# A change to a kernel

A Trainium2 kernel in Tile for eight cores. Each change is traced through the code before it is run; then its result is given, and at the end why.

## The inputs

From the reference program:

~~~python
kernel_name = 'mk_conv_preact_d1_conv_nchw128_13a5b9'
~~~

The reference program's inputs, by name, type and shape, before any split over the cores:

~~~text
x: bfloat16 [2, 128, 256, 256]
L0_conv_D: bfloat16 [1, 128]
L0_conv_A_re0: bfloat16 [128, 64]
L0_conv_A_im0: bfloat16 [128, 64]
L0_conv_C_re0: bfloat16 [2, 128, 64]
L0_conv_C_im0: bfloat16 [2, 128, 64]
L0_conv_log_dt0: bfloat16 [128]
L0_conv_A_re1: bfloat16 [128, 64]
L0_conv_A_im1: bfloat16 [128, 64]
L0_conv_C_re1: bfloat16 [2, 128, 64]
L0_conv_C_im1: bfloat16 [2, 128, 64]
L0_conv_log_dt1: bfloat16 [128]
~~~

## The kernel

This version passes the check below.

~~~python
import math
import concourse.bass as bass
from concourse import mybir
from concourse.kernels.custom_comms.operand import get_peer_info
from concourse.libnrt import PhysicalAddress, logical_to_physical_core_id
BF = mybir.dt.bfloat16
F32 = mybir.dt.float32
I32 = mybir.dt.int32
A = mybir.AluOpType
ACTF = mybir.ActivationFunctionType
MAGIC = float(1.5 * 2**23)
PI2 = 2.0 * math.pi
S = 3
NCH = 8
FIRST = (1, 1, 2)
def input_shard_spec():
    ch = ("core_a", "core_b", "hbm")
    spec = {"x": (None, ch, None, None), "L0_conv_D": (None, ch)}
    for k in "01":
        spec["L0_conv_A_re" + k] = (ch, None)
        spec["L0_conv_A_im" + k] = (ch, None)
        spec["L0_conv_C_re" + k] = (None, ch, None)
        spec["L0_conv_C_im" + k] = (None, ch, None)
        spec["L0_conv_log_dt" + k] = (ch,)
    return spec
def pieces(k):
    sizes = FIRST if k == 0 else (4,)
    lo = 0
    for n in sizes:
        yield lo, lo + n
        lo += n
def rev(ap, start, count):
    return bass.AP(ap.tensor, ap.offset + start * ap.ap[1][0], [list(ap.ap[0]), [-ap.ap[1][0], count]])
def bc(ap, dims):
    return bass.AP(ap.tensor, ap.offset, [list(ap.ap[0])] + [list(d) for d in dims])
def kernel(tc, ins, outs):
    nc = tc.nc
    out = outs[0]
    ins = {n: h[tuple(slice(None) for _ in h.shape)] for n, h in ins.items()}
    x = ins["x"]
    ov = out.rearrange("b c (p q) w -> p b c (q w)", p=128)
    xv = x.rearrange("b c (p q) w -> p b c (q w)", p=128)
    with (
        tc.sbuf_pool(name="const", bufs=1) as cp,
        tc.sbuf_pool(name="prep", bufs=1) as pp,
        tc.sbuf_pool(name="work", bufs=3) as wp,
        tc.tile_pool(name="scr", bufs=1, space=bass.MemoryType.DRAM) as dp,
        tc.psum_pool(name="psp", bufs=1) as psp,
        tc.psum_pool(name="pst", bufs=2) as pst,
        tc.psum_pool(name="psw", bufs=1) as psw,
        tc.psum_pool(name="psz", bufs=2) as psz,
        tc.psum_pool(name="psy", bufs=2) as psy,
    ):
        X = [cp.tile([128, 4, 512], BF, name=f"X{k}") for k in range(NCH)]
        O = [cp.tile([128, 4, 512], BF, name=f"O{k}") for k in range(NCH)]
        R = cp.tile([128, 7, S, 4, 512], BF, name="R")
        V_, S_, P_, G_ = nc.vector, nc.scalar, nc.tensor, nc.gpsimd
        nf = len(FIRST)
        TG = [None] + [cp.tile([128, 8, 257], BF, name=f"TG{g}") for g in range(1, 4)]
        away = cp.tile([8, 512], BF, name="away")
        shared = tc.collective(
            replica_groups=[list(range(8))],
            shared_outs=[R[:]] + [t[:] for t in TG[1:] + [away]],
            sems=7 * (S + nf - 1) + S + 6,
        )
        cc = shared.__enter__()
        order = tc.manual_schedule(
            engines={
                mybir.EngineType.PE,
                mybir.EngineType.DVE,
                mybir.EngineType.Activation,
                mybir.EngineType.SP,
                mybir.EngineType.Pool,
            }
        )
        order.__enter__()
        S_.preload_act_table(ACTF.Exp)
        idle = cp.tile([128, 256], BF, name="idle")
        V_.memset(idle[:], 0.0)
        ident = cp.tile([64, 64], BF, name="ident")
        V_.memset(ident[:], 0.0)
        li = cp.tile([128, 40], I32, name="li")
        spare = psw.tile([128, 256], F32, name="spare")
        def warm(n):
            for _ in range(n):
                P_.matmul(spare[:], idle[:, 0:128], idle[:], start=True, stop=True)
        pA = cp.tile([16, 2, 2, 64], BF, name="pA")
        pC = cp.tile([32, 2, 2, 64], BF, name="pC")
        ldt = cp.tile([128, 2, 16], BF, name="ldt")
        Db = cp.tile([128, 16], BF, name="Db")
        def load_x(k, lo=0, hi=4, queue=nc.sync):
            g, b = k // 2, k % 2
            queue.dma_start(out=X[k][:, lo:hi], in_=xv[:, b, 4 * g + lo : 4 * g + hi])
        for k in range(2):
            nc.sync.dma_start(out=pA[:, 1, k], in_=ins[f"L0_conv_A_im{k}"])
            S_.dma_start(out=pA[:, 0, k], in_=ins[f"L0_conv_A_re{k}"])
        for k, queue in enumerate((nc.sync, G_)):
            queue.dma_start(out=ldt[:, k], in_=ins[f"L0_conv_log_dt{k}"].partition_broadcast(128))
        for j, k, queue in ((0, 0, S_), (1, 0, nc.sync), (0, 1, S_), (1, 1, G_)):
            queue.dma_start(
                out=pC[:, j, k], in_=ins[f"L0_conv_C_{'im' if j else 're'}{k}"].rearrange("d h n -> (d h) n")
            )
        G_.affine_select(
            out=ident[:], in_=ident[:], compare_op=A.not_equal, fill=1.0, base=0, pattern=[[-1, 64]], channel_multiplier=1
        )
        G_.iota(li[:, 0:8], pattern=[[32, 8]], base=0, channel_multiplier=0)
        G_.iota(li[:, 8:40], pattern=[[1, 32]], base=0, channel_multiplier=0)
        G_.dma_start(out=Db[:], in_=ins["L0_conv_D"].rearrange("o h -> (o h)").partition_broadcast(128))
        for k in range(5):
            load_x(k)
        power = cp.tile([128, 1], F32, name="power")
        V_.memset(power[:], -0.5)
        L = cp.tile([128, 40], F32, name="L")
        phi = cp.tile([128, 5], F32, name="phi")
        for half, vals in enumerate(((0.25, 0.5, 0.25, 0.25, 0.0), (0.5, -0.25, 0.0, 0.25, 0.0))):
            for j, v in enumerate(vals):
                V_.memset(phi[64 * half : 64 * half + 64, j : j + 1], v)
        ones = cp.tile([128, 128], F32, name="ones")
        V_.memset(ones[:], 1.0 / (128.0 * 2048.0))
        column = cp.tile([128, 1], BF, name="column")
        V_.memset(column[:], 1.0)
        V_.tensor_copy(L[:], li[:])
        PTA = pst.tile([128, 2, 4, 2, 4], F32, name="PTA", tag="tb")
        PTC = pst.tile([128, 4, 4, 2, 4], F32, name="PTC", tag="tb")
        halves = [slice(0, 64), slice(64, 128)]
        for rows in halves:
            for j in range(2):
                for k in range(2):
                    P_.matmul(PTA[rows, j, :, k, :], pA[:, j, k], ident[0:16, 0:16], start=True, stop=True)
        for rows in halves:
            for j in range(2):
                for k in range(2):
                    P_.matmul(PTC[rows, 2 * j : 2 * j + 2, :, k, :], pC[:, j, k], ident[0:32, 0:32], start=True, stop=True)
        warm(7)
        dt = cp.tile([128, 32], F32, name="dt")
        S_.activation(
            dt[:].rearrange("p (g k h) -> p k g h", g=4, k=2), ldt[:].rearrange("p k (g h) -> p k g h", g=4), ACTF.Exp
        )
        PA = cp.tile([128, 2, 32], F32, name="PA")
        PC = cp.tile([128, 4, 32], F32, name="PC")
        ar = cp.tile([128, 32], F32, name="ar")
        at = cp.tile([128, 32], F32, name="at")
        V_.tensor_copy(PA[:], PTA[:].rearrange("p j g k h -> p j (g k h)"))
        V_.tensor_tensor(ar[:], PA[:, 0], dt[:], A.mult)
        XE = [pp.tile([128, 8, 40], F32, name=f"xe{g}") for g in range(4)]
        SB = [pp.tile([128, 144 if g == 0 else 128], F32, name=f"sb{g}") for g in range(4)]
        SV = [pp.tile([128, 8, 32], F32, name=f"sv{g}") for g in range(4)]
        E1 = cp.tile([128, 32], F32, name="E1")
        S_.activation(E1[:], ar[:], ACTF.Exp)
        def amplitudes(g, engine):
            xl = XE[g]
            engine.tensor_tensor(xl[:], bc(ar[:, 8 * g :], [[1, 8], [0, 40]]), bc(L[:], [[0, 8], [1, 40]]), A.mult)
            S_.activation(xl[:], xl[:], ACTF.Exp)
        def phases(g):
            e8 = at[:, 8 * g :]
            n = 144 if g == 0 else 128
            ya = pp.tile([128, 8, 8], F32, name=f"ya{g}", tag="ya", bufs=2)
            ta = pp.tile([128, 144], F32, name=f"ta{g}", tag="ta", bufs=2)
            yb = pp.tile([128, 8, 32], F32, name=f"yb{g}", tag="yb", bufs=2)
            tv = yb[:].rearrange("p e b -> p (e b)")
            ra = pp.tile([128, 144], F32, name=f"ra{g}", tag="ra")
            rv = pp.tile([128, 256], F32, name=f"rv{g}", tag="rv")
            V_.tensor_tensor(ya[:], bc(e8, [[1, 8], [0, 8]]), bc(L[:], [[0, 8], [1, 8]]), A.mult)
            V_.tensor_tensor(yb[:], bc(e8, [[1, 8], [0, 32]]), bc(L[:, 8:40], [[0, 8], [1, 32]]), A.mult)
            V_.tensor_tensor(
                ta[:, 0:128].rearrange("p (v e a) -> p v e a", v=2, e=8),
                bc(ya[:], [[0, 2], [8, 8], [1, 8]]),
                bc(phi[:], [[1, 2], [0, 8], [0, 8]]),
                A.add,
            )
            if g == 0:
                one_step(ta[:, 128:144], 0, 8)
                V_.tensor_scalar(PC[:], PTC[:].rearrange("p j g k h -> p j (g k h)"), 2.0, None, A.mult)
            V_.tensor_scalar(tv, tv, phi[:, 2:3], None, A.add)
            V_.tensor_scalar(ra[:, 0:n], ta[:, 0:n], MAGIC, MAGIC, A.add, A.subtract)
            V_.tensor_scalar(rv[:], tv, MAGIC, MAGIC, A.add, A.subtract)
            V_.tensor_tensor(ra[:, 0:n], ta[:, 0:n], ra[:, 0:n], A.subtract)
            if g == 0:
                V_.reciprocal(inv[:, :, 0:8], inv[:, :, 0:8])
            V_.tensor_tensor(rv[:], tv, rv[:], A.subtract)
            S_.activation(SB[g][:], ra[:, 0:n], ACTF.Sin, scale=PI2)
            S_.activation(SV[g][:].rearrange("p e b -> p (e b)"), rv[:], ACTF.Sin, scale=PI2)
        def one_step(dst, lo, n):
            V_.tensor_tensor(
                dst.rearrange("p (v e) -> p v e", v=2),
                bc(at[:, lo:], [[0, 2], [1, n]]),
                bc(phi[:, 3:5], [[1, 2], [0, n]]),
                A.add,
            )
        V_.scalar_tensor_tensor(at[:], PA[:, 1], 1.0 / PI2, dt[:], A.mult, A.mult)
        amplitudes(0, G_)
        S_.preload_act_table(ACTF.Sin)
        def small(name, n=1):
            return cp.tile([128, n, 32], F32, name=name)
        sq, inv, wv, q1, q2, Gv = small("sq", 2), small("inv"), small("wv", 2), small("q1", 4), small("q2", 4), small("Gv", 4)
        ec, h1, h2 = sq, q1, q2
        K = small("K", 4)
        G_.tensor_tensor(sq[:], PA[:], PA[:], A.mult)
        G_.tensor_tensor(inv[:, 0], sq[:, 0], sq[:, 1], A.add)
        def ratios(lo, n):
            e = slice(lo, lo + n)
            G_.tensor_tensor(wv[:, :, e], PA[:, :, e], bc(inv[:, 0, lo:], [[0, 2], [1, n]]), A.mult)
            G_.tensor_tensor(q1[:, :, e], PC[:, :, e], bc(wv[:, 0, lo:], [[0, 4], [1, n]]), A.mult)
            G_.tensor_tensor(q2[:, :, e], PC[:, :, e], bc(wv[:, 1, lo:], [[0, 4], [1, n]]), A.mult)
            G_.tensor_tensor(Gv[:, 0:2, e], q1[:, 0:2, e], q2[:, 2:4, e], A.add)
            G_.tensor_tensor(Gv[:, 2:4, e], q1[:, 2:4, e], q2[:, 0:2, e], A.subtract)
        def step_factor(engine, lo, n, turn):
            e = slice(lo, lo + n)
            engine.tensor_tensor(
                ec[:, :, e], turn.rearrange("p (v e) -> p v e", v=2), bc(E1[:, lo:], [[0, 2], [1, n]]), A.mult
            )
            yield
            engine.tensor_scalar(ec[:, 0, e], ec[:, 0, e], 1.0, None, A.subtract)
            engine.tensor_tensor(h2[:, :, e], Gv[:, :, e], bc(ec[:, 1, lo:], [[0, 4], [1, n]]), A.mult)
            engine.tensor_tensor(h1[:, :, e], Gv[:, :, e], bc(ec[:, 0, lo:], [[0, 4], [1, n]]), A.mult)
            yield
            engine.tensor_tensor(K[:, 0:2, e], h1[:, 0:2, e], h2[:, 2:4, e], A.subtract)
            engine.tensor_tensor(K[:, 2:4, e], h1[:, 2:4, e], h2[:, 0:2, e], A.add)
            yield
        phases(0)
        ratios(0, 8)
        XN, ends = {}, {}
        def stats(k):
            g = k // 2
            mv = wp.tile([128, 2], F32, name=f"mv{k}", tag="mv")
            st = wp.tile([128, 4], F32, name=f"st{k}", tag="st")
            sc = wp.tile([128, 2, 4], F32, name=f"sc{k}", tag="sc")
            sp = psp.tile([128, 4], F32, name=f"sp{k}", tag="sp")
            XN[k] = wp.tile([128, 4, 512], BF, name=f"xn{k}", tag="xn", bufs=2)
            def squares():
                S_.activation(O[k][:], X[k][:], ACTF.Square, accum_out=mv[:, 1:2])
            def sums():
                for i in range(16):
                    c, w = divmod(i, 4)
                    P_.matmul(sp[:, 0:1], X[k][:, c, 128 * w : 128 * w + 128], column[:], start=i == 0, stop=i == 15)
                V_.tensor_copy(mv[:, 0:1], sp[:, 0:1])
            def total():
                P_.matmul(sp[:, 2:4], ones[:], mv[:], start=True, stop=True)
                V_.tensor_copy(st[:, 0:2], sp[:, 2:4])
                V_.tensor_tensor(st[:, 2:3], st[:, 0:1], st[:, 0:1], A.mult)
                V_.tensor_tensor(st[:, 3:4], st[:, 1:2], st[:, 2:3], A.subtract)
                V_.tensor_scalar(st[:, 3:4], st[:, 3:4], 0.0, 1e-5, A.max, A.add)
            def root():
                v, y, w = st[:, 3:4], st[:, 1:2], st[:, 2:3]
                if k < 2:
                    G_.tensor_tensor(y, v, power[:], A.pow)
                    return
                yi = y.bitcast(I32)
                V_.tensor_scalar(yi, v.bitcast(I32), 1, None, A.logical_shift_right)
                V_.tensor_scalar(yi, yi, -1, 0x5F3759DF, A.mult, A.add)
                for _ in range(3):
                    V_.scalar_tensor_tensor(w, y, v, y, A.mult, A.mult)
                    V_.tensor_scalar(w, w, -0.5, 1.5, A.mult, A.add)
                    V_.tensor_tensor(y, y, w, A.mult)
            def scales():
                V_.scalar_tensor_tensor(st[:, 2:3], st[:, 0:1], -1.0, st[:, 1:2], A.mult, A.mult)
                d4 = Db[:, 4 * g : 4 * g + 4]
                V_.tensor_scalar(sc[:, 0], d4, st[:, 1:2], 1.0, A.mult, A.add)
                V_.tensor_scalar(sc[:, 1], d4, st[:, 2:3], None, A.mult)
            def normal(c):
                cs = slice(c, c + 1) if k == 0 else slice(0, 4)
                V_.tensor_scalar(XN[k][:, cs], X[k][:, cs], st[:, 1:2], st[:, 2:3], A.mult, A.add)
            def skip(c):
                lo, hi = sc[:, 0, c : c + 1], sc[:, 1, c : c + 1]
                if k == 0:
                    V_.tensor_scalar(O[k][:, c], X[k][:, c], lo, hi, A.mult, A.add)
                    return
                S_.activation(O[k][:, c], X[k][:, c], ACTF.Identity, bias=hi, scale=lo)
            return dict(squares=squares, sums=sums, total=total, root=root, scales=scales, normal=normal, skip=skip)
        first = stats(0)
        first["squares"]()
        first["sums"]()
        def backwards(ap, n):
            return bass.AP(ap.tensor, ap.offset + n - 1, [list(ap.ap[0]), [-1, n]])
        KS = {}
        def taps(g):
            xe, sb, sv = XE[g], SB[g], SV[g]
            own = step_factor(V_, 0, 8, sb[:, 128:144]) if g == 0 else iter(())
            next(own, None)
            V_.tensor_tensor(
                sb[:, 0:128].rearrange("p (v e a) -> p v e a", v=2, e=8),
                sb[:, 0:128].rearrange("p (v e a) -> p v e a", v=2, e=8),
                bc(xe[:], [[0, 2], [40, 8], [1, 8]]),
                A.mult,
            )
            next(own, None)
            V_.tensor_tensor(sv[:], sv[:], xe[:, :, 8:40], A.mult)
            next(own, None)
            M = pp.tile([128, 2, 8, 8], F32, name=f"M{g}", tag="M", bufs=2)
            t = pp.tile([128, 2, 8, 8], F32, name=f"t{g}", tag="t", bufs=2)
            for c in range(2):
                for dst, part in ((M, 0), (t, 1)):
                    first, way = (7, -1) if c == 0 else (0, 1)
                    V_.tensor_tensor(
                        dst[:, c],
                        bc(K[:, 2 * part + c, 8 * g :], [[1, 8], [0, 8]]),
                        bc(sb[:, 64 * part + first :], [[8, 8], [way, 8]]),
                        A.mult,
                    )
            V_.tensor_tensor(M[:], M[:], t[:], A.add)
            yield
            KS[g] = pp.tile([8, 8, 2, 32], BF, name=f"ks{g}", tag="ks", bufs=2)
            kp = [pst.tile([8, 4, 2, 32], F32, name=f"kp{g}{v}", tag="tb") for v in range(2)]
            for e in range(8):
                P_.matmul(kp[e // 4][:, e % 4, 0], M[:, 0, e], backwards(sv[:, e], 32), start=True, stop=True)
                P_.matmul(kp[e // 4][:, e % 4, 1], M[:, 1, e], sv[:, e], start=True, stop=True)
            yield
            for v in range(2):
                S_.activation(KS[g][:].rearrange("a (h v) c b -> a v h c b", v=2)[:, v], kp[v][:], ACTF.Copy)
            yield
        T = {}
        def rows(scr, lo=0, n=4):
            return bass.AP(scr.tensor, scr.offset + 1024 * lo, [[2, 128], [512, 2 * n], [1, 257]])
        def flat(scr):
            return scr.rearrange("e (c a b) -> a e c b", c=2, a=8)
        def toeplitz(g):
            if g == 0:
                scr = dp.tile([8, 512], BF, name=f"scr{g}")
                nc.sync.dma_start(out=flat(scr[:]), in_=KS[g][:])
                yield
                for lo, n in ((0, 1), (1, 3)):
                    t = cp.tile([128, n, 2, 258], BF, name=f"T{g}{lo}")
                    for c in range(n):
                        T[4 * g + lo + c] = t[:, c, 0], t[:, c, 1]
                    nc.sync.dma_start(out=t[:].rearrange("p h v f -> p (h v) f")[:, :, 0:257], in_=rows(scr[:], lo, n))
                return
            scr = dp.tile([8, 512], BF, name=f"scr{g}")
            t = TG[g]
            for c in range(4):
                T[4 * g + c] = t[:, 2 * c], t[:, 2 * c + 1]
            spread = cp.tile([128, 8, 257], BF, name=f"spread{g}", tag="spread")
            there, back = cc.sems[7 * (S + nf - 1) + S + 2 * (g - 1) :][:2]
            for arm in tc.SwitchCoreId([mybir.EngineType.Pool, mybir.EngineType.SP], n=128):
                rank = arm.logical % 8
                base = arm.logical - rank
                def pa(r):
                    phys = logical_to_physical_core_id(base + r, arm.node_id_4, trn_type="TRN2")
                    return PhysicalAddress.from_phys(phys, node_id=arm.pa.node_id)
                def send(r, out, in_, sem):
                    to = get_peer_info(arm.pa, pa(r))
                    cc.remote_dma(
                        out,
                        in_,
                        remote_sem=sem,
                        pid=to.peer_pid,
                        routing_id=to.peer_routing_id,
                        dma_engine_mask=to.peer_dma_mask,
                    )
                def arrivals(r):
                    return get_peer_info(pa(r), arm.pa).peer_dma_mask.bit_count()
                if rank == 0:
                    send(g, away[:], KS[g][:].rearrange("a e c b -> a (e c b)"), there)
                    cc.wait_inc(back, arrivals(g), acquire=[t[:]])
                    continue
                G_.dma_start(out=flat(scr[:]), in_=KS[g][:])
                G_.dma_start(out=t[:], in_=rows(scr[:]))
                if rank == g:
                    cc.wait_inc(there, arrivals(0), acquire=[away[:]])
                    lent = dp.tile([8, 512], BF, name="lent")
                    G_.dma_start(out=flat(lent[:]), in_=away[:].rearrange("a (e c b) -> a e c b", e=8, c=2))
                    G_.dma_start(out=spread[:], in_=rows(lent[:]))
                    send(0, t[:].rearrange("p e f -> p (e f)"), spread[:].rearrange("p e f -> p (e f)"), back)
            yield
        def gather(k, which=range(nf)):
            def rsem(r, i):
                return cc.sems[(r - 1) * (S + nf - 1) + (k % S if i == 0 else S + i - 1)]
            credit = cc.sems[7 * (S + nf - 1) :][:S]
            b, g, s = k % 2, k // 2, k % S
            travel = [(i, lo, hi) for i, (lo, hi) in enumerate(pieces(k)) if i in which]
            def free(arm, pa, r, slot, **kw):
                to = get_peer_info(arm.pa, pa(r))
                cc.remote_sem_update(
                    credit[slot],
                    pid=to.peer_pid,
                    routing_id=to.peer_routing_id,
                    dma_engine_mask=to.peer_dma_mask & -to.peer_dma_mask,
                    **kw,
                )
            for arm in tc.SwitchCoreId([mybir.EngineType.Pool, mybir.EngineType.SP], n=128):
                rank = arm.logical % 8
                base = arm.logical - rank
                def pa(r):
                    phys = logical_to_physical_core_id(base + r, arm.node_id_4, trn_type="TRN2")
                    return PhysicalAddress.from_phys(phys, node_id=arm.pa.node_id)
                if rank == 0:
                    if k == 0 and 0 in which:
                        load_x(NCH - 1)
                        cc.wait_entry_barrier(synchronizes=[R[:]])
                    for i, lo, hi in travel:
                        nc.sync.dma_start(out=ov[:, b, 4 * g + lo : 4 * g + hi], in_=O[k][:, lo:hi])
                        for r in (1, 4, 5, 2, 6, 7, 3):
                            slot = R[:, r - 1, s, lo:hi]
                            n = get_peer_info(pa(r), arm.pa).peer_dma_mask.bit_count()
                            cc.wait_inc(rsem(r, i), n, acquire=[slot])
                            ch = 16 * r + 4 * g
                            nc.sync.dma_start(out=ov[:, b, ch + lo : ch + hi], in_=slot)
                    if 0 <= k - 1 < NCH - S:
                        free(arm, pa, 1, (k - 1) % S, release=[R[:, :, (k - 1) % S]])
                else:
                    to = get_peer_info(arm.pa, pa(0))
                    if k >= S:
                        cc.wait_inc(credit[s], 1, block_collective=True)
                        if rank == 1:
                            for r in range(2, 8):
                                free(arm, pa, r, s)
                    for i, lo, hi in travel:
                        cc.remote_dma(
                            R[:, rank - 1, s, lo:hi],
                            O[k][:, lo:hi],
                            remote_sem=rsem(rank, i),
                            pid=to.peer_pid,
                            routing_id=to.peer_routing_id,
                            dma_engine_mask=to.peer_dma_mask,
                        )
                    if k == 0 and 0 in which:
                        load_x(NCH - 1, queue=G_)
        def rows_pass(n):
            k, c = divmod(n, 4)
            t1, xi = T[4 * (k // 2) + c][0], XN[k][:, c]
            z = psz.tile([128, 2, 256], F32, name=f"z{n}", tag="z")
            for cq in range(2):
                for rq in range(2):
                    lhs = bass.AP(xi.tensor, xi.offset + 256 * rq + cq, [list(xi.ap[0]), [2, 128]])
                    P_.matmul(z[:, cq], lhs, rev(t1, 255 + rq, 256), start=rq == 0, stop=rq == 1)
            zs = wp.tile([128, 2, 256], BF, name=f"zs{n}", tag="zs")
            ends[2] = S_.activation(zs[:], z[:], ACTF.Copy)
            return zs
        def columns_pass(n, zs):
            k, c = divmod(n, 4)
            t2 = T[4 * (k // 2) + c][1]
            y = psy.tile([128, 2, 256], F32, name=f"y{n}", tag="y")
            for iq in range(2):
                for cq in range(2):
                    zi = zs[:, cq]
                    lhs = bass.AP(zi.tensor, zi.offset + iq, [list(zi.ap[0]), [2, 128]])
                    ends[1] = P_.matmul(y[:, iq], lhs, rev(t2, 255 + cq, 256), start=cq == 0, stop=cq == 1)
            ends[0] = V_.tensor_tensor(O[k][:, c], y[:].rearrange("p q w -> p (q w)"), O[k][:, c], A.add)
        def convs(k, between=None):
            held = None
            for c in range(4):
                n = 4 * k + c
                zs = rows_pass(n)
                if held:
                    columns_pass(*held)
                held = n, zs
                if n == 0:
                    columns_pass(*held)
                    held = None
                if between:
                    between(c)
            columns_pass(*held)
        warm(10)
        one = taps(0)
        next(one)
        rest = cp.tile([128, 2, 48], F32, name="rest")
        turn = cp.tile([128, 48], F32, name="turn")
        one_step(rest[:, 0], 8, 24)
        V_.tensor_scalar(rest[:, 1], rest[:, 0], MAGIC, MAGIC, A.add, A.subtract)
        V_.reciprocal(inv[:, :, 8:32], inv[:, :, 8:32])
        V_.tensor_tensor(rest[:, 1], rest[:, 0], rest[:, 1], A.subtract)
        next(one)
        next(one)
        S_.activation(turn[:], rest[:, 1], ACTF.Sin, scale=PI2)
        load = toeplitz(0)
        next(load)
        load_x(5)
        next(load, None)
        load_x(6)
        S_.preload_act_table(ACTF.Exp)
        for g in range(1, 4):
            amplitudes(g, G_)
        S_.preload_act_table(ACTF.Sin)
        ratios(8, 24)
        first["total"]()
        first["root"]()
        for _ in step_factor(G_, 8, 24, turn[:]):
            pass
        phases(1)
        warm(10)
        second = stats(1)
        second["sums"]()
        warm(16)
        first["scales"]()
        first["normal"](0)
        first["skip"](0)
        for c in range(1, 4):
            first["normal"](c)
        two = taps(1)
        next(two)
        def between(c):
            if c == 0:
                gather(0, (0,))
                second["squares"]()
                next(two)
                next(two)
                for i in range(1, 4):
                    first["skip"](i)
            if c == 1:
                second["total"]()
                second["root"]()
            if c == 2:
                gather(0, (1,))
                next(toeplitz(1))
                second["scales"]()
                second["normal"](0)
        convs(0, between)
        behind = [ends[j].ins for j in range(3)]
        gather(0, (2,))
        second["skip"](0)
        convs(1, lambda c: second["skip"](c + 1) if c < 3 else None)
        order.__exit__(None, None, None)
        with tc.issue_after(behind[0]), tc.issue_after(behind[1]), tc.issue_after(behind[2]):
            gather(1)
            for k in range(2, NCH):
                one = stats(k)
                for name in ("squares", "sums", "total", "root", "scales"):
                    one[name]()
                one["normal"](0)
                for c in range(4):
                    one["skip"](c)
                for g in (2,) if k == 2 else ():
                    phases(g)
                    for _ in taps(g):
                        pass
                    for _ in toeplitz(g):
                        pass
                convs(k)
                gather(k)
                for g in (3,) if k == 2 else ():
                    phases(g)
                    for _ in taps(g):
                        pass
                    for _ in toeplitz(g):
                        pass
        shared.__exit__(None, None, None)
~~~

## The check

Each version is built for the chip and then run in the instruction-level simulator with its race detector on. The run must end, and the outputs must be finite and agree with the reference within bounds. A version can fail by a data race, a semaphore race, a deadlock, NaN or inf, wrong values, a read of memory that it has not written, or a refusal by the build. The simulator fills memory that was never written with NaN and refuses most reads of bytes that still belong to an earlier tile. Tile gives a tile its slot at its first write; tiles of one tag take their slots in the order in which the code first writes them, while other ready work may be reordered; a deadlock over slots is found when the kernel is built.

## Change 1, to the kernel above

~~~diff
--- before.py
+++ after.py
@@ -308,27 +308,32 @@
             for v in range(2):
                 S_.activation(KS[g][:].rearrange("a (h v) c b -> a v h c b", v=2)[:, v], kp[v][:], ACTF.Copy)
             yield
-        T = {}
+        T, SCR = {}, {}
+        spread = cp.tile([128, 8, 257], BF, name="spread")
         def rows(scr, lo=0, n=4):
             return bass.AP(scr.tensor, scr.offset + 1024 * lo, [[2, 128], [512, 2 * n], [1, 257]])
         def flat(scr):
             return scr.rearrange("e (c a b) -> a e c b", c=2, a=8)
-        def toeplitz(g):
-            if g == 0:
-                scr = dp.tile([8, 512], BF, name=f"scr{g}")
-                nc.sync.dma_start(out=flat(scr[:]), in_=KS[g][:])
-                yield
-                for lo, n in ((0, 1), (1, 3)):
-                    t = cp.tile([128, n, 2, 258], BF, name=f"T{g}{lo}")
-                    for c in range(n):
-                        T[4 * g + lo + c] = t[:, c, 0], t[:, c, 1]
-                    nc.sync.dma_start(out=t[:].rearrange("p h v f -> p (h v) f")[:, :, 0:257], in_=rows(scr[:], lo, n))
-                return
+        def toeplitz0():
+            g = 0
             scr = dp.tile([8, 512], BF, name=f"scr{g}")
+            nc.sync.dma_start(out=flat(scr[:]), in_=KS[g][:])
+            yield
+            for lo, n in ((0, 1), (1, 3)):
+                t = cp.tile([128, n, 2, 258], BF, name=f"T{g}{lo}")
+                for c in range(n):
+                    T[4 * g + lo + c] = t[:, c, 0], t[:, c, 1]
+                nc.sync.dma_start(out=t[:].rearrange("p h v f -> p (h v) f")[:, :, 0:257], in_=rows(scr[:], lo, n))
+        def toeplitz(g, step=0):
             t = TG[g]
             for c in range(4):
                 T[4 * g + c] = t[:, 2 * c], t[:, 2 * c + 1]
-            spread = cp.tile([128, 8, 257], BF, name=f"spread{g}", tag="spread")
+            if step == 0:
+                SCR[g] = (
+                    dp.tile([8, 512], BF, name=f"scr{g}"),
+                    dp.tile([8, 512], BF, name=f"lent{g}"),
+                )
+            scr, lent = SCR[g]
             there, back = cc.sems[7 * (S + nf - 1) + S + 2 * (g - 1) :][:2]
             for arm in tc.SwitchCoreId([mybir.EngineType.Pool, mybir.EngineType.SP], n=128):
                 rank = arm.logical % 8
@@ -349,18 +354,19 @@
                 def arrivals(r):
                     return get_peer_info(pa(r), arm.pa).peer_dma_mask.bit_count()
                 if rank == 0:
-                    send(g, away[:], KS[g][:].rearrange("a e c b -> a (e c b)"), there)
-                    cc.wait_inc(back, arrivals(g), acquire=[t[:]])
-                    continue
-                G_.dma_start(out=flat(scr[:]), in_=KS[g][:])
-                G_.dma_start(out=t[:], in_=rows(scr[:]))
-                if rank == g:
-                    cc.wait_inc(there, arrivals(0), acquire=[away[:]])
-                    lent = dp.tile([8, 512], BF, name="lent")
-                    G_.dma_start(out=flat(lent[:]), in_=away[:].rearrange("a (e c b) -> a e c b", e=8, c=2))
-                    G_.dma_start(out=spread[:], in_=rows(lent[:]))
+                    if step == 0:
+                        send(g, away[:], KS[g][:].rearrange("a e c b -> a (e c b)"), there)
+                    else:
+                        cc.wait_inc(back, arrivals(g), acquire=[t[:]])
+                elif step == 0:
+                    nc.sync.dma_start(out=flat(scr[:]), in_=KS[g][:])
+                    nc.sync.dma_start(out=t[:], in_=rows(scr[:]))
+                    if rank == g:
+                        cc.wait_inc(there, arrivals(0), acquire=[away[:]])
+                        nc.sync.dma_start(out=flat(lent[:]), in_=away[:].rearrange("a (e c b) -> a e c b", e=8, c=2))
+                        nc.sync.dma_start(out=spread[:], in_=rows(lent[:]))
+                elif rank == g:
                     send(0, t[:].rearrange("p e f -> p (e f)"), spread[:].rearrange("p e f -> p (e f)"), back)
-            yield
         def gather(k, which=range(nf)):
             def rsem(r, i):
                 return cc.sems[(r - 1) * (S + nf - 1) + (k % S if i == 0 else S + i - 1)]
@@ -461,7 +467,7 @@
         next(one)
         next(one)
         S_.activation(turn[:], rest[:, 1], ACTF.Sin, scale=PI2)
-        load = toeplitz(0)
+        load = toeplitz0()
         next(load)
         load_x(5)
         next(load, None)
@@ -493,6 +499,7 @@
                 second["squares"]()
                 next(two)
                 next(two)
+                toeplitz(1)
                 for i in range(1, 4):
                     first["skip"](i)
             if c == 1:
@@ -500,12 +507,12 @@
                 second["root"]()
             if c == 2:
                 gather(0, (1,))
-                next(toeplitz(1))
                 second["scales"]()
                 second["normal"](0)
         convs(0, between)
         behind = [ends[j].ins for j in range(3)]
         gather(0, (2,))
+        toeplitz(1, 1)
         second["skip"](0)
         convs(1, lambda c: second["skip"](c + 1) if c < 3 else None)
         order.__exit__(None, None, None)
@@ -522,14 +529,14 @@
                     phases(g)
                     for _ in taps(g):
                         pass
-                    for _ in toeplitz(g):
-                        pass
+                    toeplitz(g)
                 convs(k)
                 gather(k)
                 for g in (3,) if k == 2 else ():
                     phases(g)
                     for _ in taps(g):
                         pass
-                    for _ in toeplitz(g):
-                        pass
+                    toeplitz(g)
+                if k in (3, 4):
+                    toeplitz(k - 1, 1)
         shared.__exit__(None, None, None)
~~~

### Trace

1. Hunks in order.
 - (a) `T = {}` becomes `T, SCR = {}, {}`. One `spread` tile `[128, 8, 257]` BF is made once in `cp`, replacing three tiles of tag `spread`. `toeplitz(0)` becomes the generator `toeplitz0`. `toeplitz(g, step=0)` becomes a plain function, with `scr{g}` and `lent{g}` kept in `SCR[g]`.
 - (b) The arms are split. Step 0 holds core 0's send into `away` and, elsewhere, the loads of `t` and `spread`, moved from `G_` to `nc.sync`. Step 1 holds core 0's `wait_inc(back, ...)` and rank g's return send.
 - (c) `load = toeplitz0()`.
 - (d) `toeplitz(1)` moves to `c == 0`; its call at `c == 2` goes; `toeplitz(1, 1)` follows `gather(0, (2,))`.
 - (e) In the late loop, `toeplitz(g)` runs for 2 and 3 at k == 2, and `toeplitz(k - 1, 1)` at k == 3 and 4.

2. Names and generators. `toeplitz0` keeps its `yield` between the scratch write and the two row loads, so `next(load)` writes `scr0` and `next(load, None)` loads T00 and T01. `toeplitz` has no `yield` left, so a plain call runs its body; no caller still iterates it. `SCR[g]` is set at step 0 and read at step 1. The calls in order are (1,0), (1,1), (2,0), (3,0), (2,1), (3,1), so every lookup finds its key. This closes.

3. Is `KS[1]` written before `toeplitz(1)` at its earlier place? `next(two)` runs once before `convs(0)`, stopping after the sum into M. At `c == 0` two more follow: the first issues the sixteen matmuls into `kp`, the second the two ACT copies into `KS[1]`. `toeplitz(1)` stands directly after them, so writer precedes reader in the text and Tile supplies the semaphore. The last `yield` of `two` is never passed, but nothing follows it.

4. Does core 0 read `TG[g]` before the return lands? On core 0 the only writer of `t` is the remote DMA, acquired at `cc.wait_inc(back, arrivals(g), acquire=[t[:]])`, now in step 1. `rows_pass` uses `T[4 * (k // 2) + c]`, so TG1 is first read at k=2, TG2 at k=4, TG3 at k=6. Step 1 for g=1 precedes `convs(1)`; for g=2 it follows `gather(3)` in iteration k=3; for g=3 it follows `gather(4)` in k=4. Each acquire is traced before the first reader: 1 before 2, 3 before 4, 4 before 6. No unwritten read on core 0.

5. Does one `spread` for three groups lose data? In text order the accesses are: write by arm 1 (1,0), read by arm 1 (1,1), write by arm 2 (2,0), write by arm 3 (3,0), read by arm 2 (2,1), read by arm 3 (3,1). The third write comes before the second read, which would overwrite on a single core. But the writes are under `if rank == g`, and each core has its own SBUF: core 2 runs only arm 2's write, core 3 only arm 3's. Core 2's send therefore reads its own load. The tile is never retired between write and read, as all six accesses name one tile.

6. That same tile orders the late blocks: (2,1) reads `spread` after (2,0) and (3,0) wrote it, so a switch block (2,1) that moves early cannot pass its own step 0. This matters for core 0, whose wait for `back` must not precede its send of `KS[2]`. The acquire of `t` in (2,1) also follows the writes of `t` by other arms in (2,0). How fine the builder tracks this between arms is not printed.

7. Could the cores deadlock? Sems: S=3, nf=3, so rsem uses 0..34, credit 35..37, and there/back 38..43 out of 44; each there/back pair belongs to one g, incremented and waited once.
 - g=1: rank 1 waits for `there` at `c == 0`. Core 0's send stands in the text after its own `gather(0, (0,))`, whose copies out of `R` on SP wait for piece 0 of ranks 1 to 7. Those pieces are sent in each rank's `gather(0, (0,))`, textually before its `toeplitz(1)`. No cycle, whichever of SP and Pool carries the wait.
 - Rank 1's pieces 1 and 2 may now sit behind the `there` wait, but core 0 waits for piece 1 only at `c == 2`, after its send.
 - `back`: core 0 waits after `gather(0, (2,))`; rank 1 sends after its own `gather(0, (2,))`, which needs only O[0].
 - g=2: core 0 waits after `gather(3)`. Rank 2's send follows its `gather(3)`, which wants credit[0]; core 0 frees slot 0 in `gather(1)` to rank 1, which forwards it in its own `gather(3)`. All earlier.
 - g=3: core 0 waits after `gather(4)`; credit[1] comes from core 0's `gather(2)`. Earlier also.

 One program text gives one block order on every core, and every wait names an increment from an earlier block or, for `back`, from another core's arm of the same block. Closed.

8. Are the moved DMAs legal on SP? All are BF to BF without accumulate, so the Trainium skill's page on DMA puts no such copy on GpSimd only. `flat(scr[:])` and `rows(scr[:])` go through `nc.sync` in `toeplitz0` in the same forms. `rows(lent[:])` gives 128 × 8 runs of 257 elements, 1024 runs over 16 engines, far under 65,535. The source repeats elements, the destination does not. `away[:]` becomes an 8-partition source with later dims inside its row: 8·2·32 = 512 elements, matching `flat(lent[:])`.

9. DRAM order on SP. `t` reads `scr` just after the write on the same queue. The DMA page of the Trainium skill says that the same queue does not order two DMAs; the completion semaphore does. `scr` and `lent` are Tile tiles, so Tile traces read-after-write and puts that wait. `rows` builds its AP from `scr.tensor` and `scr.offset`, the traced tensor itself. The reads from `away` have `acquire=[away[:]]` in front, so the switch of queue leaves them ordered behind arrival.

10. What else shares SP under the manual order? On ranks 1 to 7, `load_x(5)` and `load_x(6)` stand before, and `load_x(NCH - 1, queue=G_)` is on Pool. The printed later work on their SP does not feed `KS[1]`, so a stall at `there` holds nothing it needs. On Pool, `second["root"]` at `c == 1` follows; it feeds `normal` for k=1, which is not a condition of core 0's first send.

11. Reuse of other slots. `ks` has two buffers: KS[2] takes KS[0]'s slot and KS[3] takes KS[1]'s; all reads of KS stay in step 0. Space: `spread` is one slot of 4112 bytes per partition as before; the `lent` tiles are 8 KiB each in DRAM. Names `lent1..3` and `scr1..3` are distinct in a pool of one buffer.

12. Some arms are empty at step 1 (ranks neither 0 nor g). They have nothing to wait for; whether the builder minds an empty arm is not printed.

13. Weighing: nothing found fails. The riskiest access is core 2's send of the shared `spread` after arm 3's write in the text; `if rank == g` keeps those writes on different cores. The split wait for `back` is the next risk, closed by placing it before convs 2, 4 and 6. Left over are builder behaviours over arms. The forecast is a pass.

Verdict before the run: it passes the check (chance of passing: 82 in 100).

### Result

The version passed the check.

## Why change 1 passed

A near version deadlocked:

~~~text
concourse.bass_interp.DeadlockException: Deadlock detected!
Tile spread3_3362 (needed by I-3363, BassTileSwitchBlock from kernel.py::338) is waiting for a slot of tag 'spread' of pool 'const' (bufs=1); all of that tag's slots are held by spread2_2604.
Tile xn6_5750 (needed by I-5788, InstTensorScalarPtr from kernel.py::262) is waiting for a slot of tag 'xn' of pool 'work' (bufs=2); all of that tag's slots are held by xn4_4365, xn5_5074.
If the tiles on a line above must be live at the same time, raise bufs= for their tag or give some of them another tag.
[cut]
~~~

From that version to this one:

~~~diff
--- before.py
+++ after.py
@@ -310,4 +310,5 @@
             yield
         T, SCR = {}, {}
+        spread = cp.tile([128, 8, 257], BF, name="spread")
         def rows(scr, lo=0, n=4):
             return bass.AP(scr.tensor, scr.offset + 1024 * lo, [[2, 128], [512, 2 * n], [1, 257]])
@@ -332,7 +333,6 @@
                     dp.tile([8, 512], BF, name=f"scr{g}"),
                     dp.tile([8, 512], BF, name=f"lent{g}"),
-                    cp.tile([128, 8, 257], BF, name=f"spread{g}", tag="spread"),
                 )
-            scr, lent, spread = SCR[g]
+            scr, lent = SCR[g]
             there, back = cc.sems[7 * (S + nf - 1) + S + 2 * (g - 1) :][:2]
             for arm in tc.SwitchCoreId([mybir.EngineType.Pool, mybir.EngineType.SP], n=128):
~~~

The place where it could most easily have broken is `spread`, written in text order at (2,0), then (3,0), and only then read at (2,1), where `send(0, ...)` runs `elif rank == g`. The line `spread = cp.tile([128, 8, 257], BF, name="spread")`, made once, keeps it right: all groups use one tile, so no write waits for a release. The bytes do not clash, because the write stands under `if rank == g` and core 2 and core 3 own different SBUF.

The near version made `spread{g}` per group with `tag="spread"` in `const`, bufs=1. The message says `spread3_3362` waits for a slot held by `spread2_2604`, which stays live until (2,1), traced after (3,0). The second line fits: `xn4` and `xn5` hold the `xn` slots, and `convs(4)` and `convs(5)` read TG2, which core 0 acquires in (2,1). What kept (2,1) behind (3,0) is likely the order of the switch blocks; the message does not name that edge. The rule is the message's: one of a tag's slots must be free before another tile of that tag is first written. It is a build fault, so nothing reached a chip.

The acquires precede their readers: `toeplitz(1, 1)` before `convs(2)`, (2,1) before `convs(4)`, (3,1) before `convs(6)`.

The trace in hindsight. The forecast was right. Step 5 decided it: one tile, never retired, with the writes on different cores. It looked for an overwrite and did not name the slot cycle that a per-group tile meets.

Step 7 is false in "every wait names an increment from an earlier block or, for `back`, from another core's arm of the same block". The `there` increment also comes from core 0's arm of the same step 0 block, and the `rsem` counts from peers in the same `gather`. "core 0 waits after `gather(3)`" is false too: `cc.wait_inc` there only declares, and core 0's later reads of `t`, first in `convs(4)`, wait. The same correction holds for step 7's other waits for `there` and `back`, and for step 6's wait for `back`: the declaration holds no engine, so core 0's send of `KS[2]` could not be held by it, and at `there` it is rank 1's copy out of `away` on SP that waits.

Steps 6 and 12 left builder behaviour open; the pass settles the empty arms and the tracking between arms for this version.

To carry over. When a send is split from the load that fills its buffer, list each group's first write and last read in text order. If a later group's first write precedes an earlier group's last read, a tag with bufs=1 deadlocks unless that read can be scheduled ahead of that write; one shared tile is sound here only because each group's writer is a different core.
